# A change to a kernel

A Trainium2 kernel in raw Bass. Each change is traced through the code before it is run; then its result is given, and at the end why.

## The inputs

The reference program's inputs, by name, type and shape:

~~~text
r_bottom_output: float32 [2048, 128]
ids: int32 [2048, 26]
tbl_0: float32 [1250, 128]
tbl_1: float32 [1250, 128]
tbl_2: float32 [125000, 128]
tbl_3: float32 [12500, 128]
tbl_4: float32 [12500, 128]
tbl_5: float32 [12500, 128]
tbl_6: float32 [1000, 128]
tbl_7: float32 [12500, 128]
tbl_8: float32 [1250, 128]
tbl_9: float32 [12500, 128]
tbl_10: float32 [1000, 128]
tbl_11: float32 [12500, 128]
tbl_12: float32 [1000, 128]
tbl_13: float32 [12500, 128]
tbl_14: float32 [1000, 128]
tbl_15: float32 [1250, 128]
tbl_16: float32 [1000, 128]
tbl_17: float32 [1000, 128]
tbl_18: float32 [1000, 128]
tbl_19: float32 [1000, 128]
tbl_20: float32 [1250, 128]
tbl_21: float32 [1250, 128]
tbl_22: float32 [1000, 128]
tbl_23: float32 [12500, 128]
tbl_24: float32 [1250, 128]
tbl_25: float32 [1250, 128]
W_top1: float32 [479, 512]
b_top1: float32 [512]
W_top2: float32 [512, 256]
b_top2: float32 [256]
W_top3: float32 [256, 1]
~~~

## The kernel

This version passes the check below.

~~~python
from contextlib import ExitStack
import concourse.bass as bass
from concourse import mybir
LOOKED_UP = 8
def choose_tables(rows):
    small = sorted(sorted(range(len(rows)), key=lambda t: (rows[t], t))[:LOOKED_UP])
    return [t for t in range(len(rows)) if t not in small], small
def pack_groups(places):
    wanted = {7: 24, 5: 18}
    groups, start = [], 0
    for k in range(places // 3):
        height = min(wanted.get(k, 3 * k + 2), places - 1)
        groups.append((start, height, [j for j in range(3 * k, 3 * k + 3) if j > 0]))
        start += height
    return groups
def pair_order(places, features):
    def row(i, j):
        a, b = sorted((features[i], features[j]))
        return a * places - a * (a + 1) // 2 + b - a - 1
    order = []
    for _, _, cols in pack_groups(places):
        for i in range(cols[-1]):
            order += [row(i, j) for j in cols if j > i]
    return order
def dlrm_tower(nc, bottom, ids, id_rows, tables, small_tables, w1, w1_bottom, b1, w2, b2, w3, y_out):
    f32, f32r, i32 = mybir.dt.float32, mybir.dt.float32r, mybir.dt.int32
    ACT = mybir.ActivationFunctionType
    ALU = mybir.AluOpType
    BATCH, D = bottom.shape
    P = 128
    TILE = P
    HALVES = 2
    UNIT = TILE * HALVES
    UNITS = BATCH // UNIT
    SLOTS = 2 * HALVES
    H1, H2 = w1.shape[1], w2.shape[1]
    N1, N2 = H1 // P, H2 // P
    GATHERED, K = len(tables), len(small_tables)
    E = GATHERED + 1
    PLACES = E + K
    FB = 4
    TURNS = -(-E // FB)
    EVAC = HALVES * TURNS + K
    J = PLACES - 1
    ROWS = small_tables[0].shape[0]
    RCH = 8
    RP = ROWS // RCH
    assert RP * RCH == ROWS and RP <= P and all(t.shape[0] == ROWS for t in small_tables)
    HOT = 4
    PIECES = K * RCH // HOT
    RING = 4
    assert RCH == 2 * HOT and PIECES % RING == 0
    Q = 4
    QP = P // Q
    XB = 16
    BANKS = UNIT // Q // XB
    QX = UNIT // Q
    GROUPS = pack_groups(PLACES)
    PACK = 3
    CHUNKS = PACK + 1
    assert sum(h for _, h, _ in GROUPS) == P
    PACKS = Q * len(GROUPS)
    TURNED = 3
    assert EVAC % TURNED == 0
    ctx = ExitStack()
    with ctx:
        def sb(name, shape, dt):
            return ctx.enter_context(nc.sbuf_tensor(name, shape, dt))
        def pb(name, shape):
            return ctx.enter_context(nc.psum_tensor(name, shape, f32))
        def sem(name):
            return ctx.enter_context(nc.semaphore(name))
        emb = [sb(f"emb{s}", [P, E, D], f32) for s in range(SLOTS)]
        idx = [sb(f"idx{s}", [P, GATHERED], i32) for s in range(SLOTS)]
        xt = sb("xt", [P, UNIT, PLACES], f32)
        tab_hi = sb("tab_hi", [RP, K, RCH * D], f32r)
        tab_lo = sb("tab_lo", [RP, K, RCH * D], f32r)
        id_bc = sb("id_bc", [P, K, UNIT], i32)
        hot = sb("hot", [RP, RING, HOT, UNIT], f32r)
        row_i = sb("row_i", [P, RCH], i32)
        gram_sb = sb("gram_sb", [P, J, QX], f32)
        pairs = sb("pairs", [P, Q, PACK, QX], f32)
        pairs_hi = sb("pairs_hi", [P, PACK, UNIT], f32r)
        pairs_lo = sb("pairs_lo", [P, PACK, UNIT], f32r)
        bot_hi = sb("bot_hi", [P, UNIT], f32r)
        bot_lo = sb("bot_lo", [P, UNIT], f32r)
        w1_hi = sb("w1_hi", [P, CHUNKS, H1], f32r)
        w1_lo = sb("w1_lo", [P, CHUNKS, H1], f32r)
        w2_hi = sb("w2_hi", [P, N1, H2], f32r)
        w2_lo = sb("w2_lo", [P, N1, H2], f32r)
        w3_sb = sb("w3_sb", [P, N2], f32)
        b1_sb = sb("b1_sb", [P, N1], f32)
        b2_sb = sb("b2_sb", [P, N2], f32)
        h1_f = sb("h1_f", [P, 2, UNIT], f32)
        h1_hi = sb("h1_hi", [P, N1, UNIT], f32r)
        h1_lo = sb("h1_lo", [P, N1, UNIT], f32r)
        h2_sb = sb("h2_sb", [P, N2, UNIT], f32)
        y_sb = h2_sb[0:1, 0, :]
        ident = sb("ident", [P, P], f32)
        def stage(tensor, at, width):
            flat = tensor.rearrange("p a b -> p (a b)")
            return flat[:, at:at + width]
        w1_stage = stage(emb[3][:, :, :], 0, PACK * H1)
        bottom_stage = stage(emb[3][:, :, :], PACK * H1, H1)
        w2_stage = stage(emb[2][:, :, :], 0, N1 * H2)
        TAB = RCH * D
        IN_XT = 3
        spots = ([stage(xt[:, :, :], n * TAB, TAB) for n in range(IN_XT)]
                 + [stage(emb[1][:, :, :], 0, TAB), stage(emb[3][:, :, :], 0, TAB),
                    stage(emb[3][:, :, :], TAB, TAB), stage(gram_sb[:, :, :], 0, TAB),
                    stage(emb[2][:, :, :], N1 * H2, TAB)])
        assert K == len(spots) and N1 * H2 + TAB <= E * D and 2 * TAB <= E * D
        tab_stage = [spot[0:RP, :] for spot in spots]
        turned = pb("turned", [P, TURNED, FB * P])
        grams = pb("grams", [P, 2, 512])
        layer = pb("layer", [P, 2, 512])
        row_of = pb("row_of", [P, 512])
        gathered = [[sem(f"gathered{s}_{g}") for g in range(TURNS)] for s in range(SLOTS)]
        idx_in = [sem(f"idx_in{s}") for s in range(SLOTS)]
        bottom_in = [sem(f"bottom_in{s}") for s in range(SLOTS)]
        stage_zero = sem("stage_zero")
        tab_in = [sem(f"tab_in{t}") for t in range(K)]
        w1_in = sem("w1_in")
        w2_in = sem("w2_in")
        small_in = sem("small_in")
        tab_hi_done = sem("tab_hi_done")
        tab_split = sem("tab_split")
        w_hi_done = sem("w_hi_done")
        w_split = sem("w_split")
        pad_zero = sem("pad_zero")
        ident_zero = sem("ident_zero")
        ident_ready = sem("ident_ready")
        rows_made = sem("rows_made")
        rows_ready = sem("rows_ready")
        tile_begun = sem("tile_begun")
        ids_in = sem("ids_in")
        hot_ready = sem("hot_ready")
        hot_first_used = sem("hot_first_used")
        turned_ready = sem("turned_ready")
        looked_up = sem("looked_up")
        xt_ready = sem("xt_ready")
        bot_hi_ready = sem("bot_hi_ready")
        bot_lo_ready = sem("bot_lo_ready")
        gram_ready = sem("gram_ready")
        gram_out = [sem("gram_out_by_scalar"), sem("gram_out_by_vector")]
        packed = sem("packed")
        packed_by_pool = sem("packed_by_pool")
        pairs_hi_ready = sem("pairs_hi_ready")
        pairs_lo_ready = sem("pairs_lo_ready")
        layer1_done = sem("layer1_done")
        h1_hi_ready = sem("h1_hi_ready")
        h1_f_ready = sem("h1_f_ready")
        h1_lo_ready = sem("h1_lo_ready")
        layer2_done = sem("layer2_done")
        h2_ready = sem("h2_ready")
        layer3_done = sem("layer3_done")
        y_ready = sem("y_ready")
        y_stored = sem("y_stored")
        y_free = sem("y_free")
        block = ctx.enter_context(nc.Block())
        def places_of(g):
            return range(g * FB, min((g + 1) * FB, E))
        def first(u):
            return isinstance(u, int) and u == 0
        def last_unit(u):
            return isinstance(u, int) and u == UNITS - 1
        LOOKS = [("look", None, t) for t in range(K)]
        TURN0, TURN1 = ([("turn", h, g) for g in range(TURNS)] for h in range(HALVES))
        ITEMS = []
        for n in range(K):
            ITEMS.append(LOOKS[n])
            if n < TURNS:
                ITEMS.append(TURN0[n])
            else:
                ITEMS += TURN1[2 * (n - TURNS):2 * (n - TURNS) + 2]
        AHEAD = 5
        FIRST = LOOKS[0:3]
        for n in range(TURNS):
            FIRST += [TURN0[n], LOOKS[3 + n]]
        FIRST += TURN1
        EARLY = [item for item in ITEMS if item not in TURN1]
        def items_of(u):
            return FIRST if first(u) else EARLY if last_unit(u) else ITEMS
        def over_units(engine, step, apart=1):
            pairs_of_units = (UNITS - 1 - apart) // 2
            step(0, 0)
            with engine.Fori(0, pairs_of_units) as v:
                step(v * 2 + 1, 1)
                step(v * 2 + 2, 0)
            for u in range(1 + 2 * pairs_of_units, UNITS):
                step(u, u % 2)
        def fills_of(u):
            if not last_unit(u):
                return [(range(Q), n * XB) for n in range(BANKS)]
            return [(tiles, n * XB) for tiles in (range(0, Q // 2), range(Q // 2, Q)) for n in range(BANKS)]
        def copy_gram(engine, copy, u, n):
            tiles, at = fills_of(u)[n]
            rows = slice(tiles[0] * QP, (tiles[-1] + 1) * QP)
            engine.wait_ge(gram_ready, u * BANKS + n + 1)
            copy(gram_sb[rows, :, at:at + XB],
                 grams[rows, n % 2, 0:XB * J].rearrange("p (x j) -> p j x", j=J)).then_inc(gram_out[n % 2], 1)
        def send_packs(engine, numbers, done):
            for number in numbers:
                (start, height, cols), q = GROUPS[number // Q], number % Q
                engine.dma_start(
                    pairs[start:start + height, q, PACK - len(cols):PACK, :].rearrange("p c x -> p (c x)"),
                    gram_sb[q * QP:q * QP + height, cols[0] - 1:cols[-1], :].rearrange("p j x -> p (j x)"),
                ).then_inc(done, 16)
        def all_packed(engine, u):
            by_pool = len(POOL_PACKS) * 16 if last_unit(u) else 0
            engine.wait_ge(packed, (u + 1) * PACKS * 16 - by_pool)
            if by_pool:
                engine.wait_ge(packed_by_pool, by_pool)
        FIRST_PACKS, SECOND_PACKS = ([n for n in range(PACKS) if n % Q in tiles]
                                     for tiles in ((0, 1), (2, 3)))
        POOL_PACKS = SECOND_PACKS[1::5] + SECOND_PACKS[3::5]
        SP_PACKS = [n for n in SECOND_PACKS if n not in POOL_PACKS]
        @block.sync
        def _(sp):
            def load_tile(t, s):
                sp.dma_start(idx[s][:, :], ids[bass.ds(t * TILE, TILE), :]).then_inc(idx_in[s], 16)
                sp.dma_start(emb[s][:, 0, :], bottom[bass.ds(t * TILE, TILE), :]).then_inc(bottom_in[s], 16)
            sp.sem_inc(y_free, 1)
            load_tile(0, 0)
            sp.dma_start(id_bc[:, :, :], id_rows[:, 0:UNIT].partition_broadcast(P)).then_inc(ids_in, 16)
            for t in range(K):
                sp.dma_start(tab_stage[t], small_tables[t].rearrange("(p c) d -> p (c d)", c=RCH))\
                  .then_inc(tab_in[t], 16)
            sp.dma_start(w2_stage.rearrange("p (k n) -> p k n", k=N1),
                         w2.rearrange("(k p) n -> p k n", p=P)).then_inc(w2_in, 16)
            sp.dma_start(b1_sb[:, :], b1).then_inc(small_in, 16)
            sp.dma_start(b2_sb[:, :], b2).then_inc(small_in, 16)
            sp.dma_start(w3_sb[:, :], w3).then_inc(small_in, 16)
            sp.wait_ge(tab_split, IN_XT + 1)
            load_tile(1, 1)
            sp.wait_ge(stage_zero, 1)
            sp.dma_start(bottom_stage, w1_bottom).then_inc(w1_in, 16)
            at = 0
            for start, _, cols in GROUPS:
                c0 = PACK - len(cols)
                whole, width = cols[0], len(cols)
                sp.dma_start(w1_stage[start:start + whole, c0 * H1:PACK * H1],
                             w1[at:at + whole * width, :].rearrange("(i c) n -> i (c n)", c=width))\
                  .then_inc(w1_in, 16)
                at += whole * width
                for i in range(cols[0], cols[-1]):
                    n = cols[-1] - i
                    sp.dma_start(w1_stage[start + i:start + i + 1, (PACK - n) * H1:PACK * H1],
                                 w1[at:at + n, :].rearrange("(a c) n -> a (c n)", a=1)).then_inc(w1_in, 16)
                    at += n
            sp.wait_ge(tab_split, K)
            sp.wait_ge(w_split, 1)
            load_tile(2, 2)
            sp.wait_ge(w_split, 2)
            load_tile(3, 3)
            def step(u, par):
                more = not isinstance(u, int) or u + 2 < UNITS
                if more:
                    sp.wait_ge(turned_ready, u * HALVES * TURNS + TURNS)
                    load_tile((u + 2) * HALVES, par * HALVES)
                    sp.wait_ge(turned_ready, (u + 1) * HALVES * TURNS)
                    load_tile((u + 2) * HALVES + 1, par * HALVES + 1)
                if not first(u):
                    sp.wait_ge(pairs_lo_ready, u * PACK)
                for by in gram_out:
                    sp.wait_ge(by, (u + 1) * (BANKS // 2))
                if last_unit(u):
                    send_packs(sp, FIRST_PACKS, packed)
                    for by in gram_out:
                        sp.wait_ge(by, (u + 2) * (BANKS // 2))
                    send_packs(sp, SP_PACKS, packed)
                else:
                    send_packs(sp, range(PACKS), packed)
                if not first(u):
                    store(u - 1)
            def store(u):
                sp.wait_ge(y_ready, u + 1)
                sp.dma_start(y_out[bass.ds(u * UNIT, UNIT), :].rearrange("b c -> c b"), y_sb)\
                  .then_inc(y_stored, 16)
                sp.wait_ge(y_stored, (u + 1) * 16)
                sp.sem_inc(y_free, 1)
            over_units(sp, step, apart=3)
            store(UNITS - 1)
        @block.gpsimd
        def _(pool):
            pool.memset(ident[:, :], 0.0).then_inc(ident_zero, 1)
            pool.wait_ge(ident_zero, 1)
            pool.affine_select(out=ident[:, :], in_=ident[:, :], compare_op=ALU.not_equal, fill=1.0,
                               base=0, pattern=[[-1, P]], channel_multiplier=1).then_inc(ident_ready, 1)
            pool.iota(row_i[:, :], pattern=[[1, RCH]], base=0, channel_multiplier=RCH).then_inc(rows_made, 1)
            with pool.Fori(0, UNITS // 2) as v:
                for s in range(SLOTS):
                    pool.wait_ge(idx_in[s], (v + 1) * 16)
                    pool.sem_inc(tile_begun, 1)
                    for g in range(TURNS):
                        for e in places_of(g):
                            if e == 0:
                                continue
                            pool.indirect_dma_start(
                                emb[s][:, e, :], None, tables[e - 1],
                                bass.IndirectOffsetOnAxis(ap=idx[s][:, e - 1:e], axis=0),
                            ).then_inc(gathered[s][g], 16)
            pool.wait_ge(pairs_lo_ready, (UNITS - 1) * PACK)
            for by in gram_out:
                pool.wait_ge(by, (UNITS + 1) * (BANKS // 2))
            send_packs(pool, POOL_PACKS, packed_by_pool)
        @block.scalar
        def _(act):
            def table_high(t):
                act.wait_ge(tab_in[t], 16)
                nc.scalar.activation(tab_hi[:, t, :], tab_stage[t], ACT.Copy).then_inc(tab_hi_done, 1)
            def w2_high():
                act.wait_ge(w2_in, 16)
                nc.scalar.activation(w2_hi[:, :, :].rearrange("p k n -> p (k n)"), w2_stage,
                                     ACT.Copy).then_inc(w_hi_done, 1)
            def w1_high():
                act.wait_ge(w1_in, (1 + sum(len(cols) for _, _, cols in GROUPS)) * 16)
                nc.scalar.activation(w1_hi[:, 0:PACK, :].rearrange("p c n -> p (c n)"), w1_stage,
                                     ACT.Copy).then_inc(w_hi_done, 1)
                nc.scalar.activation(w1_hi[:, PACK, :], bottom_stage, ACT.Copy).then_inc(w_hi_done, 1)
                act.wait_ge(small_in, 3 * 16)
            def to_xt(u, n, item):
                kind, h, k = item
                src = turned[:, n % TURNED, :]
                if kind == "turn":
                    act.wait_ge(turned_ready, (u * HALVES + h) * TURNS + k + 1)
                    e = places_of(k)
                    dst = xt[:, h * TILE:(h + 1) * TILE, e[0]:e[-1] + 1]
                    src = src[:, 0:len(e) * P].rearrange("p (e b) -> p b e", b=P)
                else:
                    act.wait_ge(looked_up, u * K + k + 1)
                    dst, src = xt[:, :, E + k], src[:, 0:UNIT]
                nc.scalar.activation(dst, src, ACT.Copy).then_inc(xt_ready, 1)
            def next_ids(u):
                act.wait_ge(hot_ready, (u + 1) * PIECES)
                act.dma_start(id_bc[:, :, :], id_rows[:, bass.ds((u + 1) * UNIT, UNIT)].partition_broadcast(P))\
                   .then_inc(ids_in, 16)
            def gram_copies(u, fills):
                for n in fills:
                    copy_gram(act, lambda out, x: nc.scalar.activation(out, x, ACT.Copy), u, n)
            def pairs_high(u):
                all_packed(act, u)
                for c in range(PACK):
                    nc.scalar.activation(pairs_hi[:, c, :].rearrange("p (q x) -> p q x", q=Q), pairs[:, :, c, :],
                                         ACT.Copy).then_inc(pairs_hi_ready, 1)
            def bottom_high(u):
                if not first(u):
                    act.wait_ge(layer1_done, u * N1)
                nc.scalar.activation(bot_hi[:, :], xt[:, :, 0], ACT.Copy).then_inc(bot_hi_ready, 1)
            def h1_high(u, parts):
                for n in parts:
                    if n >= 2:
                        act.wait_ge(h1_lo_ready, u * N1 + n - 1)
                    act.wait_ge(layer1_done, u * N1 + n + 1)
                    out = layer[:, n % 2, 0:UNIT]
                    nc.scalar.activation(h1_f[:, n % 2, :], out, ACT.Relu, bias=b1_sb[:, n:n + 1])\
                      .then_inc(h1_f_ready, 1)
                    nc.scalar.activation(h1_hi[:, n, :], out, ACT.Relu, bias=b1_sb[:, n:n + 1])\
                      .then_inc(h1_hi_ready, 1)
            def h2_out(u):
                act.wait_ge(y_free, u + 1)
                for m in range(N2):
                    act.wait_ge(layer2_done, u * N2 + m + 1)
                    nc.scalar.activation(h2_sb[:, m, :], layer[:, m % 2, 0:UNIT], ACT.Relu,
                                         bias=b2_sb[:, m:m + 1]).then_inc(h2_ready, 1)
            def y_row(u):
                act.wait_ge(layer3_done, u + 1)
                nc.scalar.activation(y_sb, layer[0:1, 0, 0:UNIT], ACT.Copy).then_inc(y_ready, 1)
            def next_item(u, n):
                if n == 0:
                    act.wait_ge(gram_ready, (u + 1) * BANKS)
                if n == 1:
                    act.wait_ge(bot_lo_ready, u + 1)
                to_xt(u + 1, n, ITEMS[n])
            def step(u, par):
                for n, item in enumerate(items_of(u)):
                    if n < AHEAD:
                        continue
                    if item == LOOKS[-1] and not last_unit(u):
                        next_ids(u)
                    to_xt(u, n, item)
                if not first(u):
                    pairs_high(u - 1)
                gram_copies(u, (0, 2))
                if first(u):
                    w1_high()
                if last_unit(u):
                    for n, item in enumerate(TURN1):
                        to_xt(u, len(EARLY) + n, item)
                    gram_copies(u, (4, 6))
                    h1_high(u - 1, range(N1))
                    bottom_high(u)
                    h2_out(u - 1)
                    y_row(u - 1)
                    return
                if not first(u):
                    h1_high(u - 1, (0, 1))
                next_item(u, 0)
                if not first(u):
                    h1_high(u - 1, (2, 3))
                bottom_high(u)
                next_item(u, 1)
                next_item(u, 2)
                if not first(u):
                    h2_out(u - 1)
                next_item(u, 3)
                next_item(u, 4)
                if not first(u):
                    y_row(u - 1)
            for t in range(4):
                table_high(t)
            act.wait_ge(tab_split, IN_XT)
            to_xt(0, 0, FIRST[0])
            table_high(4)
            to_xt(0, 1, FIRST[1])
            table_high(5)
            to_xt(0, 2, FIRST[2])
            table_high(6)
            to_xt(0, 3, FIRST[3])
            table_high(7)
            to_xt(0, 4, FIRST[4])
            w2_high()
            over_units(act, step)
            pairs_high(UNITS - 1)
            h1_high(UNITS - 1, range(N1))
            h2_out(UNITS - 1)
            y_row(UNITS - 1)
        @block.vector
        def _(dve):
            nc.vector.memset(pairs[:, :, :, :].rearrange("p q c x -> p (q c x)"), 0.0).then_inc(pad_zero, 1)
            nc.vector.memset(grams[:, 0, :], 0.0).then_inc(pad_zero, 1)
            nc.vector.memset(grams[:, 1, :], 0.0).then_inc(pad_zero, 1)
            dve.wait_ge(rows_made, 1)
            nc.vector.tensor_copy(row_of[:, 0:RCH], row_i[:, :]).then_inc(rows_ready, 1)
            dve.wait_ge(rows_ready, 1)
            def one_hot(u, n):
                t, c = n * HOT // RCH, n * HOT % RCH
                before, unit = (n - RING, u) if n >= RING else (n - RING + PIECES, u - 1)
                if n == 0:
                    dve.wait_ge(ids_in, (u + 1) * 16)
                if not first(u) or before == n - RING:
                    used = looked_up if before % 2 else hot_first_used
                    dve.wait_ge(used, unit * K + before // 2 + 1)
                nc.vector.tensor_tensor(
                    hot[:, n % RING, :, :],
                    id_bc[0:RP, t, :].unsqueeze(1).broadcast_to([RP, HOT, UNIT]),
                    row_of[0:RP, c:c + HOT].unsqueeze(2).broadcast_to([RP, HOT, UNIT]),
                    ALU.is_equal).then_inc(hot_ready, 1)
            def table_low(t):
                dve.wait_ge(tab_hi_done, t + 1)
                nc.vector.tensor_tensor(tab_lo[:, t, :], tab_stage[t], tab_hi[:, t, :].bitcast(f32),
                                        ALU.subtract).then_inc(tab_split, 1)
            one_hot(0, 0)
            one_hot(0, 1)
            table_low(0)
            table_low(1)
            one_hot(0, 2)
            one_hot(0, 3)
            for t in range(2, K):
                if t in (2, 4):
                    table_low(t)
                    table_low(t + 1)
                elif t > 5:
                    table_low(t)
                if t == 7:
                    dve.wait_ge(w_hi_done, 1)
                    nc.vector.tensor_tensor(
                        w2_lo[:, :, :].rearrange("p k n -> p (k n)"), w2_stage,
                        w2_hi[:, :, :].rearrange("p k n -> p (k n)").bitcast(f32), ALU.subtract).then_inc(w_split, 1)
                if t == 4:
                    dve.wait_ge(tab_split, t + 2)
                    nc.vector.memset(w1_stage, 0.0).then_inc(stage_zero, 1)
                one_hot(0, 2 * t)
                one_hot(0, 2 * t + 1)
            def w1_low():
                dve.wait_ge(w_hi_done, 3)
                nc.vector.tensor_tensor(
                    w1_lo[:, 0:PACK, :].rearrange("p c n -> p (c n)"), w1_stage,
                    w1_hi[:, 0:PACK, :].rearrange("p c n -> p (c n)").bitcast(f32), ALU.subtract)
                nc.vector.tensor_tensor(w1_lo[:, PACK, :], bottom_stage, w1_hi[:, PACK, :].bitcast(f32),
                                        ALU.subtract).then_inc(w_split, 1)
                dve.wait_ge(small_in, 3 * 16)
            def gram_copies(u, fills):
                for n in fills:
                    copy_gram(dve, nc.vector.tensor_copy, u, n)
            def pairs_low(u):
                all_packed(dve, u)
                for c in range(PACK):
                    dve.wait_ge(pairs_hi_ready, u * PACK + c + 1)
                    nc.vector.tensor_tensor(
                        pairs_lo[:, c, :].rearrange("p (q x) -> p q x", q=Q), pairs[:, :, c, :],
                        pairs_hi[:, c, :].rearrange("p (q x) -> p q x", q=Q).bitcast(f32),
                        ALU.subtract).then_inc(pairs_lo_ready, 1)
            def bottom_low(u):
                dve.wait_ge(bot_hi_ready, u + 1)
                nc.vector.tensor_tensor(bot_lo[:, :], xt[:, :, 0], bot_hi[:, :].bitcast(f32),
                                        ALU.subtract).then_inc(bot_lo_ready, 1)
            def h1_low(u, parts):
                for n in parts:
                    dve.wait_ge(h1_f_ready, u * N1 + n + 1)
                    dve.wait_ge(h1_hi_ready, u * N1 + n + 1)
                    nc.vector.tensor_tensor(h1_lo[:, n, :], h1_f[:, n % 2, :], h1_hi[:, n, :].bitcast(f32),
                                            ALU.subtract).then_inc(h1_lo_ready, 1)
            def one_hots(u, pieces):
                for n in pieces:
                    one_hot(u, n)
            def step(u, par):
                if not first(u):
                    one_hots(u, range(6, PIECES))
                    pairs_low(u - 1)
                gram_copies(u, (1, 3))
                if first(u):
                    w1_low()
                if last_unit(u):
                    gram_copies(u, (5, 7))
                    h1_low(u - 1, range(N1))
                    bottom_low(u)
                    return
                one_hots(u + 1, (0, 1))
                if not first(u):
                    h1_low(u - 1, (0, 1))
                one_hots(u + 1, (2, 3))
                if not first(u):
                    h1_low(u - 1, (2, 3))
                bottom_low(u)
                one_hots(u + 1, (4, 5))
            over_units(dve, step)
            pairs_low(UNITS - 1)
            h1_low(UNITS - 1, range(N1))
        @block.tensor
        def _(pe):
            pe.wait_ge(ident_ready, 1)
            pe.wait_ge(pad_zero, 3)
            def turn(u, par, n, h, g):
                s = par * HALVES + h
                if g == 0:
                    pe.wait_ge(bottom_in[s], (u - par) * 8 + 16)
                e = places_of(g)
                pe.wait_ge(gathered[s][g], ((u - par) * 8 + 16) * len([x for x in e if x]))
                for k, place in enumerate(e):
                    last = nc.tensor.transpose(turned[:, n % TURNED, k * P:(k + 1) * P],
                                               emb[s][:, place, :], ident[:, :])
                last.then_inc(turned_ready, 1)
            def look_up(u, n, t):
                out = turned[:, n % TURNED, 0:UNIT]
                if first(u):
                    pe.wait_ge(tab_split, t + 1)
                for c in range(RCH):
                    piece = (t * RCH + c) // HOT
                    if c % HOT == 0:
                        pe.wait_ge(hot_ready, u * PIECES + piece + 1)
                    for tab in (tab_hi, tab_lo):
                        last = nc.tensor.matmul(
                            out, tab[:, t, c * D:(c + 1) * D],
                            hot[:, piece % RING, c % HOT, :],
                            start=(c == 0 and tab is tab_hi), stop=(c == RCH - 1 and tab is tab_lo))
                    if c % HOT == HOT - 1 and c < RCH - 1:
                        last.then_inc(hot_first_used, 1)
                last.then_inc(looked_up, 1)
            def three_passes(out, terms):
                n = 0
                for whi, wlo, xhi, xlo in terms:
                    for w, x in ((whi, xhi), (wlo, xhi), (whi, xlo)):
                        last = nc.tensor.matmul(out, w, x, start=(n == 0), stop=(n == 3 * len(terms) - 1))
                        n += 1
                return last
            def layer1(u, parts):
                for n in parts:
                    layer1_part(u, n)
            def layer1_part(u, n):
                if first(u) and n == 0:
                    pe.wait_ge(w_split, 2)
                if n == 0:
                    pe.wait_ge(bot_lo_ready, u + 1)
                    pe.wait_ge(pairs_lo_ready, (u + 1) * PACK)
                if n >= 2:
                    pe.wait_ge(h1_hi_ready, u * N1 + n - 1)
                cols = slice(n * P, (n + 1) * P)
                terms = [(w1_hi[:, c, cols], w1_lo[:, c, cols], pairs_hi[:, c, :], pairs_lo[:, c, :])
                         for c in range(PACK)]
                terms.append((w1_hi[:, PACK, cols], w1_lo[:, PACK, cols], bot_hi[:, :], bot_lo[:, :]))
                three_passes(layer[:, n % 2, 0:UNIT], terms).then_inc(layer1_done, 1)
            def layer2(u):
                pe.wait_ge(h1_lo_ready, (u + 1) * N1)
                for m in range(N2):
                    cols = slice(m * P, (m + 1) * P)
                    terms = [(w2_hi[:, k, cols], w2_lo[:, k, cols], h1_hi[:, k, :], h1_lo[:, k, :])
                             for k in range(N1)]
                    three_passes(layer[:, m % 2, 0:UNIT], terms).then_inc(layer2_done, 1)
            def layer3(u):
                pe.wait_ge(h2_ready, (u + 1) * N2)
                for m in range(N2):
                    last = nc.tensor.matmul(layer[0:1, 0, 0:UNIT], w3_sb[:, m:m + 1], h2_sb[:, m, :],
                                            start=(m == 0), stop=(m == N2 - 1))
                last.then_inc(layer3_done, 1)
            def gram(u, fills):
                for n in fills:
                    if not first(u) or n >= 2:
                        pe.wait_ge(gram_out[n % 2], u * (BANKS // 2) + n // 2)
                    tiles, at = fills_of(u)[n]
                    for x in range(XB):
                        for q in tiles:
                            b = q * QX + at + x
                            last = nc.tensor.matmul(
                                grams[QP * q:QP * q + J, n % 2, x * J:(x + 1) * J],
                                xt[:, b, 0:J], xt[:, b, 1:PLACES], start=True, stop=True)
                    last.then_inc(gram_ready, 1)
            def to_xt(u, par, n, item):
                kind, h, k = item
                if not first(u) or n >= TURNED:
                    pe.wait_ge(xt_ready, u * EVAC + n - TURNED + 1)
                if kind == "turn":
                    turn(u, par, n, h, k)
                else:
                    look_up(u, n, k)
            def step(u, par):
                for n, item in enumerate(items_of(u)):
                    if n >= AHEAD:
                        to_xt(u, par, n, item)
                if last_unit(u):
                    pe.wait_ge(xt_ready, u * EVAC + len(EARLY))
                    gram(u, range(BANKS))
                    for n, item in enumerate(TURN1):
                        to_xt(u, par, len(EARLY) + n, item)
                    pe.wait_ge(xt_ready, (u + 1) * EVAC)
                    gram(u, range(BANKS, 2 * BANKS))
                    layer1(u - 1, range(N1))
                    layer2(u - 1)
                    layer3(u - 1)
                    return
                pe.wait_ge(xt_ready, (u + 1) * EVAC)
                gram(u, range(BANKS))
                if first(u):
                    pe.wait_ge(small_in, 3 * 16)
                    for n in range(AHEAD):
                        to_xt(u + 1, 1 - par, n, ITEMS[n])
                    return
                layer1(u - 1, (0, 1))
                to_xt(u + 1, 1 - par, 0, ITEMS[0])
                layer1(u - 1, (2, 3))
                to_xt(u + 1, 1 - par, 1, ITEMS[1])
                to_xt(u + 1, 1 - par, 2, ITEMS[2])
                layer2(u - 1)
                to_xt(u + 1, 1 - par, 3, ITEMS[3])
                to_xt(u + 1, 1 - par, 4, ITEMS[4])
                layer3(u - 1)
            for n in range(AHEAD):
                to_xt(0, 0, n, FIRST[n])
            over_units(pe, step)
            layer1(UNITS - 1, range(N1))
            layer2(UNITS - 1)
            layer3(UNITS - 1)
TABLES = 26
def kernel(**inputs):
    import numpy as np
    import concourse.bacc as bacc
    from concourse.bass_utils import run_bass_kernel_spmd
    nc = bacc.Bacc("TRN2", target_bir_lowering=False, num_devices=1)
    arrays = {}
    def give(name, a):
        a = np.ascontiguousarray(a)
        arrays[name] = a
        return nc.dram_tensor(name, a.shape, mybir.dt.from_np(a.dtype), kind="ExternalInput").ap()
    def columns(a):
        return np.asarray(a).reshape(-1, 128).T
    large, small = choose_tables([inputs[f"tbl_{t}"].shape[0] for t in range(TABLES)])
    features = [0] + [t + 1 for t in large + small]
    places = len(features)
    order = pair_order(places, features)
    ids, w1 = np.asarray(inputs["ids"]), np.asarray(inputs["W_top1"])
    bottom = give("bottom", inputs["r_bottom_output"])
    y = nc.dram_tensor("y", (bottom.shape[0], 1), mybir.dt.float32, kind="ExternalOutput").ap()
    dlrm_tower(
        nc, bottom,
        give("ids_large", ids[:, large]),
        give("ids_small", ids[:, small].T),
        [give(f"tbl_{t}", inputs[f"tbl_{t}"]) for t in large],
        [give(f"tbl_{t}", inputs[f"tbl_{t}"]) for t in small],
        give("w1_pairs", w1[order]),
        give("w1_bottom", w1[len(order):]),
        give("b_top1", columns(inputs["b_top1"])),
        give("w_top2", inputs["W_top2"]),
        give("b_top2", columns(inputs["b_top2"])),
        give("w_top3", columns(inputs["W_top3"])),
        y)
    r = run_bass_kernel_spmd(nc, [arrays], core_ids=[0])
    return r.results[0]["y"]
~~~

## The check

Each version is built for the chip and then run in the instruction-level simulator with its race detector on. The run must end, and the outputs must be finite and agree with the reference within bounds. A version can fail by a data race, a semaphore race, a deadlock, NaN or inf, wrong values, a read of memory that it has not written, or a refusal by the build. The simulator fills memory that was never written with NaN and refuses most reads of bytes that still belong to an earlier tile.

## Change 1, to the kernel above

~~~diff
--- before.py
+++ after.py
@@ -53,7 +53,7 @@
     Q = 4
     QP = P // Q
     XB = 16
-    BANKS = UNIT // Q // XB
+    FILLS = UNIT // Q // XB * HALVES
     QX = UNIT // Q
     GROUPS = pack_groups(PLACES)
     PACK = 3
@@ -166,21 +166,13 @@
             return isinstance(u, int) and u == UNITS - 1
         LOOKS = [("look", None, t) for t in range(K)]
         TURN0, TURN1 = ([("turn", h, g) for g in range(TURNS)] for h in range(HALVES))
-        ITEMS = []
-        for n in range(K):
-            ITEMS.append(LOOKS[n])
-            if n < TURNS:
-                ITEMS.append(TURN0[n])
-            else:
-                ITEMS += TURN1[2 * (n - TURNS):2 * (n - TURNS) + 2]
-        AHEAD = 5
-        FIRST = LOOKS[0:3]
-        for n in range(TURNS):
-            FIRST += [TURN0[n], LOOKS[3 + n]]
-        FIRST += TURN1
-        EARLY = [item for item in ITEMS if item not in TURN1]
-        def items_of(u):
-            return FIRST if first(u) else EARLY if last_unit(u) else ITEMS
+        def early(u):
+            ahead = 3 if first(u) else 0
+            mixed = LOOKS[0:ahead]
+            for n in range(K - ahead):
+                mixed += LOOKS[ahead + n:ahead + n + 1] + TURN0[n:n + 1]
+            return mixed
+        EARLY = K + TURNS
         def over_units(engine, step, apart=1):
             pairs_of_units = (UNITS - 1 - apart) // 2
             step(0, 0)
@@ -189,14 +181,13 @@
                 step(v * 2 + 2, 0)
             for u in range(1 + 2 * pairs_of_units, UNITS):
                 step(u, u % 2)
-        def fills_of(u):
-            if not last_unit(u):
-                return [(range(Q), n * XB) for n in range(BANKS)]
-            return [(tiles, n * XB) for tiles in (range(0, Q // 2), range(Q // 2, Q)) for n in range(BANKS)]
+        def gram_fill(n):
+            half = FILLS // HALVES
+            return ([range(0, Q // 2), range(Q // 2, Q)][n // half], n % half * XB)
         def copy_gram(engine, copy, u, n):
-            tiles, at = fills_of(u)[n]
+            tiles, at = gram_fill(n)
             rows = slice(tiles[0] * QP, (tiles[-1] + 1) * QP)
-            engine.wait_ge(gram_ready, u * BANKS + n + 1)
+            engine.wait_ge(gram_ready, u * FILLS + n + 1)
             copy(gram_sb[rows, :, at:at + XB],
                  grams[rows, n % 2, 0:XB * J].rearrange("p (x j) -> p j x", j=J)).then_inc(gram_out[n % 2], 1)
         def send_packs(engine, numbers, done):
@@ -236,7 +227,11 @@
             sp.wait_ge(stage_zero, 1)
             sp.dma_start(bottom_stage, w1_bottom).then_inc(w1_in, 16)
             at = 0
-            for start, _, cols in GROUPS:
+            for k, (start, _, cols) in enumerate(GROUPS):
+                if k == len(GROUPS) - 2:
+                    sp.wait_ge(tab_split, K)
+                    sp.wait_ge(w_split, 1)
+                    load_tile(2, 2)
                 c0 = PACK - len(cols)
                 whole, width = cols[0], len(cols)
                 sp.dma_start(w1_stage[start:start + whole, c0 * H1:PACK * H1],
@@ -248,9 +243,6 @@
                     sp.dma_start(w1_stage[start + i:start + i + 1, (PACK - n) * H1:PACK * H1],
                                  w1[at:at + n, :].rearrange("(a c) n -> a (c n)", a=1)).then_inc(w1_in, 16)
                     at += n
-            sp.wait_ge(tab_split, K)
-            sp.wait_ge(w_split, 1)
-            load_tile(2, 2)
             sp.wait_ge(w_split, 2)
             load_tile(3, 3)
             def step(u, par):
@@ -258,21 +250,17 @@
                 if more:
                     sp.wait_ge(turned_ready, u * HALVES * TURNS + TURNS)
                     load_tile((u + 2) * HALVES, par * HALVES)
+                for by in gram_out:
+                    sp.wait_ge(by, u * (FILLS // 2) + FILLS // 4)
+                send_packs(sp, FIRST_PACKS, packed)
+                if not first(u):
+                    store(u - 1)
+                if more:
                     sp.wait_ge(turned_ready, (u + 1) * HALVES * TURNS)
                     load_tile((u + 2) * HALVES + 1, par * HALVES + 1)
-                if not first(u):
-                    sp.wait_ge(pairs_lo_ready, u * PACK)
                 for by in gram_out:
-                    sp.wait_ge(by, (u + 1) * (BANKS // 2))
-                if last_unit(u):
-                    send_packs(sp, FIRST_PACKS, packed)
-                    for by in gram_out:
-                        sp.wait_ge(by, (u + 2) * (BANKS // 2))
-                    send_packs(sp, SP_PACKS, packed)
-                else:
-                    send_packs(sp, range(PACKS), packed)
-                if not first(u):
-                    store(u - 1)
+                    sp.wait_ge(by, (u + 1) * (FILLS // 2))
+                send_packs(sp, SP_PACKS if last_unit(u) else SECOND_PACKS, packed)
             def store(u):
                 sp.wait_ge(y_ready, u + 1)
                 sp.dma_start(y_out[bass.ds(u * UNIT, UNIT), :].rearrange("b c -> c b"), y_sb)\
@@ -300,9 +288,8 @@
                                 emb[s][:, e, :], None, tables[e - 1],
                                 bass.IndirectOffsetOnAxis(ap=idx[s][:, e - 1:e], axis=0),
                             ).then_inc(gathered[s][g], 16)
-            pool.wait_ge(pairs_lo_ready, (UNITS - 1) * PACK)
             for by in gram_out:
-                pool.wait_ge(by, (UNITS + 1) * (BANKS // 2))
+                pool.wait_ge(by, UNITS * (FILLS // 2))
             send_packs(pool, POOL_PACKS, packed_by_pool)
         @block.scalar
         def _(act):
@@ -366,59 +353,50 @@
             def y_row(u):
                 act.wait_ge(layer3_done, u + 1)
                 nc.scalar.activation(y_sb, layer[0:1, 0, 0:UNIT], ACT.Copy).then_inc(y_ready, 1)
-            def next_item(u, n):
-                if n == 0:
-                    act.wait_ge(gram_ready, (u + 1) * BANKS)
-                if n == 1:
-                    act.wait_ge(bot_lo_ready, u + 1)
-                to_xt(u + 1, n, ITEMS[n])
             def step(u, par):
-                for n, item in enumerate(items_of(u)):
-                    if n < AHEAD:
+                for n, item in enumerate(early(u)):
+                    if first(u) and n < 5:
                         continue
+                    if not first(u):
+                        if n == 0:
+                            act.wait_ge(gram_ready, u * FILLS)
+                        if n == 1:
+                            act.wait_ge(bot_lo_ready, u)
                     if item == LOOKS[-1] and not last_unit(u):
                         next_ids(u)
                     to_xt(u, n, item)
                 if not first(u):
                     pairs_high(u - 1)
-                gram_copies(u, (0, 2))
+                gram_copies(u, range(0, FILLS // 2, 2))
                 if first(u):
                     w1_high()
-                if last_unit(u):
-                    for n, item in enumerate(TURN1):
-                        to_xt(u, len(EARLY) + n, item)
-                    gram_copies(u, (4, 6))
-                    h1_high(u - 1, range(N1))
-                    bottom_high(u)
-                    h2_out(u - 1)
-                    y_row(u - 1)
-                    return
-                if not first(u):
+                else:
                     h1_high(u - 1, (0, 1))
-                next_item(u, 0)
+                to_xt(u, EARLY, TURN1[0])
                 if not first(u):
                     h1_high(u - 1, (2, 3))
                 bottom_high(u)
-                next_item(u, 1)
-                next_item(u, 2)
+                to_xt(u, EARLY + 1, TURN1[1])
                 if not first(u):
                     h2_out(u - 1)
-                next_item(u, 3)
-                next_item(u, 4)
+                to_xt(u, EARLY + 2, TURN1[2])
                 if not first(u):
                     y_row(u - 1)
+                to_xt(u, EARLY + 3, TURN1[3])
+                to_xt(u, EARLY + 4, TURN1[4])
+                gram_copies(u, range(FILLS // 2, FILLS, 2))
             for t in range(4):
                 table_high(t)
             act.wait_ge(tab_split, IN_XT)
-            to_xt(0, 0, FIRST[0])
+            to_xt(0, 0, early(0)[0])
             table_high(4)
-            to_xt(0, 1, FIRST[1])
+            to_xt(0, 1, early(0)[1])
             table_high(5)
-            to_xt(0, 2, FIRST[2])
+            to_xt(0, 2, early(0)[2])
             table_high(6)
-            to_xt(0, 3, FIRST[3])
+            to_xt(0, 3, early(0)[3])
             table_high(7)
-            to_xt(0, 4, FIRST[4])
+            to_xt(0, 4, early(0)[4])
             w2_high()
             over_units(act, step)
             pairs_high(UNITS - 1)
@@ -506,24 +484,17 @@
                     one_hot(u, n)
             def step(u, par):
                 if not first(u):
-                    one_hots(u, range(6, PIECES))
+                    one_hots(u, range(RING, PIECES))
                     pairs_low(u - 1)
-                gram_copies(u, (1, 3))
+                gram_copies(u, range(1, FILLS // 2, 2))
                 if first(u):
                     w1_low()
-                if last_unit(u):
-                    gram_copies(u, (5, 7))
+                else:
                     h1_low(u - 1, range(N1))
-                    bottom_low(u)
-                    return
-                one_hots(u + 1, (0, 1))
-                if not first(u):
-                    h1_low(u - 1, (0, 1))
-                one_hots(u + 1, (2, 3))
-                if not first(u):
-                    h1_low(u - 1, (2, 3))
                 bottom_low(u)
-                one_hots(u + 1, (4, 5))
+                if not last_unit(u):
+                    one_hots(u + 1, range(RING))
+                gram_copies(u, range(FILLS // 2 + 1, FILLS, 2))
             over_units(dve, step)
             pairs_low(UNITS - 1)
             h1_low(UNITS - 1, range(N1))
@@ -596,8 +567,8 @@
             def gram(u, fills):
                 for n in fills:
                     if not first(u) or n >= 2:
-                        pe.wait_ge(gram_out[n % 2], u * (BANKS // 2) + n // 2)
-                    tiles, at = fills_of(u)[n]
+                        pe.wait_ge(gram_out[n % 2], u * (FILLS // 2) + n // 2)
+                    tiles, at = gram_fill(n)
                     for x in range(XB):
                         for q in tiles:
                             b = q * QX + at + x
@@ -614,38 +585,27 @@
                 else:
                     look_up(u, n, k)
             def step(u, par):
-                for n, item in enumerate(items_of(u)):
-                    if n >= AHEAD:
-                        to_xt(u, par, n, item)
-                if last_unit(u):
-                    pe.wait_ge(xt_ready, u * EVAC + len(EARLY))
-                    gram(u, range(BANKS))
-                    for n, item in enumerate(TURN1):
-                        to_xt(u, par, len(EARLY) + n, item)
-                    pe.wait_ge(xt_ready, (u + 1) * EVAC)
-                    gram(u, range(BANKS, 2 * BANKS))
-                    layer1(u - 1, range(N1))
-                    layer2(u - 1)
-                    layer3(u - 1)
-                    return
-                pe.wait_ge(xt_ready, (u + 1) * EVAC)
-                gram(u, range(BANKS))
+                for n, item in enumerate(early(u)):
+                    to_xt(u, par, n, item)
+                pe.wait_ge(xt_ready, u * EVAC + EARLY)
+                gram(u, range(FILLS // 2))
                 if first(u):
                     pe.wait_ge(small_in, 3 * 16)
-                    for n in range(AHEAD):
-                        to_xt(u + 1, 1 - par, n, ITEMS[n])
-                    return
-                layer1(u - 1, (0, 1))
-                to_xt(u + 1, 1 - par, 0, ITEMS[0])
-                layer1(u - 1, (2, 3))
-                to_xt(u + 1, 1 - par, 1, ITEMS[1])
-                to_xt(u + 1, 1 - par, 2, ITEMS[2])
-                layer2(u - 1)
-                to_xt(u + 1, 1 - par, 3, ITEMS[3])
-                to_xt(u + 1, 1 - par, 4, ITEMS[4])
-                layer3(u - 1)
-            for n in range(AHEAD):
-                to_xt(0, 0, n, FIRST[n])
+                else:
+                    layer1(u - 1, (0, 1))
+                to_xt(u, par, EARLY, TURN1[0])
+                if not first(u):
+                    layer1(u - 1, (2, 3))
+                to_xt(u, par, EARLY + 1, TURN1[1])
+                if not first(u):
+                    layer2(u - 1)
+                to_xt(u, par, EARLY + 2, TURN1[2])
+                if not first(u):
+                    layer3(u - 1)
+                to_xt(u, par, EARLY + 3, TURN1[3])
+                to_xt(u, par, EARLY + 4, TURN1[4])
+                pe.wait_ge(xt_ready, (u + 1) * EVAC)
+                gram(u, range(FILLS // 2, FILLS))
             over_units(pe, step)
             layer1(UNITS - 1, range(N1))
             layer2(UNITS - 1)
~~~

### Trace

1. Hunks in order.
 - `BANKS` becomes `FILLS` = 256/4/16*2 = 8.
 - `ITEMS`/`FIRST`/`AHEAD` give way to `early(u)` and `EARLY` = 8+5 = 13.
 - `gram_fill` splits every unit's gram into halves; `copy_gram` counts by `FILLS`.
 - SP: `load_tile(2, 2)` moves inside the w1 loop (emb[2], idx[2]). `step` sends packs in two halves, stores between them, and drops its `pairs_lo_ready` wait.
 - Pool: drops its `pairs_lo_ready` wait; gram_out target is `UNITS * 4`.
 - ACT: `next_item` goes, its waits move to the step head, and TURN1 is spread between h1, `bottom_high`, h2 and y.
 - DVE: `one_hots` split at RING=4, with copies in two halves.
 - PE: `step` is reordered to match.

2. Constants: GATHERED=18, E=19, PLACES=27, TURNS=5, EVAC=18, PIECES=16, PACKS=36. `early(0)` is L0 L1 L2 L3 T0 L4 T1 L5 T2 L6 T3 L7 T4, 13 items. Later units give L0 T0 L1 T1 L2 T2 L3 T3 L4 T4 L5 L6 L7, also 13. With five TURN1 items that makes 18 = EVAC, and `mixed` is a slice, so LOOKS is not altered.

3. Can the start deadlock, now that item 3 is L3 and item 4 is T0? ACT runs table_high 0-3, L0, table 4, L1, table 5, L2, table 6, L3, table 7, T0, w2. PE's L3 needs `xt_ready` 1, `tab_split` 4 and `hot_ready` 8. DVE supplies pieces 6,7 once `looked_up` is 2. DVE's table_low(7) needs `tab_hi_done` 8, which follows L3. Piece 15 needs `looked_up` 6, that is L5 at item 7, whose `xt_ready` 5 is T0's evacuation. The chain is acyclic.

4. Does the moved `load_tile(2, 2)` overwrite staged data or block itself? emb[2] holds w2_stage and table 7. The waits `sp.wait_ge(tab_split, K)` and `sp.wait_ge(w_split, 1)` travel with it, and neither needs w1 loaded. Step 3 shows both are reached.

5. Removed `pairs_lo_ready` waits: can FIRST_PACKS of unit u overwrite pairs still being read? SP waits both gram_out semaphores for u*4+2. ACT's copies 0,2 follow `pairs_high(u - 1)`, and DVE's copies 1,3 follow `pairs_low(u - 1)`. ScalarE and VectorE are strict FIFO, and their copy increments come after those reads. Closed, for Pool too, whose target is the final 4*UNITS.

6. gram_sb reuse: copies for u follow `all_packed(act, u - 1)` and `all_packed(dve, u - 1)`, at 576*u. No pack of u is issued until copies of u have completed on both engines, so later increments cannot help meet that wait. For the last unit, 18 first packs plus SP_PACKS (11) plus 7 Pool packs is 36.

7. Moved store: SP in step u waits `y_ready` u. ACT's `y_row(u - 1)` comes after TURN1[2], whose rows were loaded in step u-2. No cycle. `h2_out(u)` wants `y_free` u+1, which `store(u - 1)` supplies.

8. xt between units: at n == 0 ACT waits `gram_ready` u*8, all of the previous unit's fills. At n == 1 (T0) it waits `bot_lo_ready` u, before place 0 is overwritten. PE's first half reads b 0..127 after `xt_ready` u*18+13, which covers T0-T4 and all looks. The second half waits (u+1)*18.

9. Who orders `bottom_high(u)` against the write it reads? It reads `xt[:, :, 0]`, all 256 columns. Columns 128..255 of place 0 are written by `to_xt(u, EARLY, TURN1[0])`, places 0..3, also on ACT. In unit 0 the sequence is that activation, then `if not first(u)` skipped twice (h1 and the `layer1_done` wait), then `nc.scalar.activation(bot_hi[:, :], xt[:, :, 0], ACT.Copy)`. They are adjacent, with no wait on `xt_ready`.

10. Was this ordered before? In the old step, `gram_copies(u, ...)` came between, and its wait on `gram_ready` followed PE's wait on `xt_ready` (u+1)*18. The last unit also had TURN1, then copies (4, 6), then `bottom_high`. Now the preceding copies wait only for the first-half fills, which depend on `xt_ready` u*18+13; TURN1[0] is count u*18+14.

11. Do later units close it? For u=1, `h1_high(0, (2, 3))` and `layer1_done` 4 stand between. PE's layer1 part 3 needs `h1_hi_ready` 2, which ACT gave before TURN1[0]. PE's TURN1[0] waits `xt_ready` 18+11. DVE's `h1_lo_ready` 2, awaited by part 3, also rests on parts 0 and 1. None implies 18+14, so the pair is unordered there too, though with instructions between.

12. Does queue order on ACT suffice? Strict FIFO concerns start and completion order. The Trainium skill on the Vector engine warns that a same-engine read-after-write without a semaphore can read stale data: it reports a tile's tail read stale by the next op, and a ScalarE accumulator output read stale as the next op's scale. The kernel itself waits on its own increments for such pairs: `pool.wait_ge(ident_zero, 1)`, `dve.wait_ge(rows_ready, 1)`, and even `dve.wait_ge(tab_split, t + 2)` before a memset over bytes DVE has just read. So the pair in step 9 is a real unordered access.

13. `bottom_low` on DVE reads the same columns after `bot_hi_ready`, an increment from a later ACT instruction than TURN1[0]. FIFO completion covers that one; only ACT's own read is exposed.

14. Other places: the layer bank 0 read by `y_row(u - 2)` precedes TURN1[3], whose `xt_ready` PE waits before the next layer1. `one_hots(u + 1, range(4))` needs the `ids_in` that ACT sent before L7. Gram halves keep bank reuse behind `gram_out[n % 2]`, u*4 + n//2. No fault there.

15. Weighing: everything else closes. The unsynchronised ACT write of xt place 0, columns 128..255, read back by `bottom_high`, is present on every schedule, first in unit 0. The forecast is a data race reported on xt. The remaining doubt is whether the detector takes ScalarE's queue order as sufficient.

Verdict before the run: it fails with a data race (chance of passing: 21 in 100).

### Result

The version failed with a data race.

~~~text
RaceCondition: Single-core race (core 0)
READ(xt) without proper synchronization with prior op WRITE(xt) which is Activation instruction #28, but this READ is only synchronized with Activation instructions through #24.
Prior Instruction I-798 : ACT Activation wait:S[turned_ready]>=6 out=[dt.float32@xt_set+3456:[[6912, 128], [27, 128], [1, 4]]] in=[dt.float32@turned_set+512:[[1536, 128], [1, 128], [128, 4]], 0, 1, 0] func=ActivationFunctionType.Copy  update:S[xt_ready]++1
Current Instruction I-799 : ACT Activation out=[dt.float32r@bot_hi_set:[[256, 128], [1, 256]]] in=[dt.float32@xt_set:[[6912, 128], [27, 256]], 0, 1, 0] func=ActivationFunctionType.Copy  update:S[bot_hi_ready]++1
~~~

## Trying a fix

Steps 9 to 11 found it: I-798 is `TURN1[0]` writing `xt`, prior Activation #28; I-799 is `bottom_high(0)` writing `bot_hi`, whose read of `xt` is synchronized only through #24. The wait belongs in `bottom_high`, covering every unit: count `u * EVAC + EARLY + 1`.

~~~diff
--- before.py
+++ after.py
@@ -334,4 +334,5 @@
                 if not first(u):
                     act.wait_ge(layer1_done, u * N1)
+                act.wait_ge(xt_ready, u * EVAC + EARLY + 1)
                 nc.scalar.activation(bot_hi[:, :], xt[:, :, 0], ACT.Copy).then_inc(bot_hi_ready, 1)
             def h1_high(u, parts):
~~~

`xt_ready` reaches 18u + 14 exactly when `TURN1[0]` completes, so place 0 is whole before ScalarE reads it, and `bottom_low` inherits the order through `bot_hi_ready`. The increment comes from an earlier ScalarE instruction, so no cycle arises, and later ones follow the wait. The remaining risk is a second fault in the rearranged packs, stores or ring, hidden because the first run stopped in unit 0; the recount of those chains found none. Chance of passing: 88 in 100.

The patched version passed the check.

The run confirms that the self-wait in `bottom_high` ends the reported race and that the rearranged packs, stores and ring pass with it; the patched version was not run on a chip. It cures the fault, giving up only ScalarE's overlap of that read with its own write. By count, `bottom_high` moved behind `TURN1[3]` would also serve: PE waits there for `xt_ready` u\*18+14. No run tested that.

## Why change 1 failed

The deciding rule, from the message and the code's own waits, is that queue order does not cover a same-engine read after write. Before the change, `gram_copies` stood between all turns and `bottom_high`, and their `gram_ready` rested on `xt_ready` (u+1)\*EVAC. The Trainium skill on the Vector engine reports stale reads measured on trn2 for VectorE pairs and for a ScalarE accumulator output used as the next op's scale, and adds that the vendor's compiler treats a same-engine read after write as needing a semaphore. The run here shows the missing order, not a wrong value on a chip.

The trace in hindsight. Steps 9, 10 and 12 decided it: the write, the lost indirect wait and the same-engine rule. Step 6 is false in "until copies of u have completed on both engines": FIRST_PACKS wait each `gram_out` only for u\*4+2, two of each engine's four copies. Its conclusion stands, since copies 0 to 3 already follow `all_packed` of u-1. Step 7's "loaded in step u-2" fails for u=1, whose rows come from the prologue's `load_tile(3, 3)`. The result settles the doubt left in step 15: the detector does not take ScalarE's queue order as sufficient. Step 11's claim for later units was not run to a report; the patched version's wait covers them too. The trace named no second fault, and the patched version showed none.

To carry over. When a reorder moves an engine's own read nearer its own write, find which wait between them used to imply the write's completion, and recompute what count the remaining waits reach.
